# A change to a kernel

A Trainium2 kernel in Tile for eight cores. Each change is traced through the code before it is run; then its result is given, and at the end why.

## The reference

~~~python
import numpy as np
import jax
import jax.numpy as jnp
def _softmax(x, axis=-1):
    return jax.nn.softmax(x, axis=axis)
def _gelu(x):
    return jax.nn.gelu(x, approximate=True)
def _silu(x):
    return jax.nn.silu(x)
def _sigmoid(x):
    return jax.nn.sigmoid(x)
def _layernorm(x, axis=-1, eps=1e-05):
    m = jnp.mean(x, axis=axis, keepdims=True)
    v = jnp.var(x, axis=axis, keepdims=True)
    return (x - m) / jnp.sqrt(v + eps)
def _scatter_add(tgt, idx, src, axis=0):
    return tgt.at[idx].add(src)
def _segment_sum(src, seg, n):
    return jax.ops.segment_sum(src, seg, n)
kernel_name = 'mk_prb_d1_jaxref_r8_c8433b'
def setup_float32(seed: int=0):
    np.random.seed(seed)
    _w = jnp.asarray
    def _L0_attn_setup():
        import jax, jax.numpy as jnp
        import numpy as np
        import math
        B, SEQ, DIM, HEADS = (1, 256, 256, 8)
        L_INIT = 0.8 - 0.6 * math.exp(-0.3 * 1)
        EPS = 1e-06
        key = jax.random.key(0)
        ks = jax.random.split(key, 9)
        x = jax.random.normal(ks[0], (B, SEQ, DIM), jnp.float32)
        l_q1 = jax.random.normal(ks[1], (HEADS,), jnp.float32) * 0.1
        l_k1 = jax.random.normal(ks[2], (HEADS,), jnp.float32) * 0.1
        l_q2 = jax.random.normal(ks[3], (HEADS,), jnp.float32) * 0.1
        l_k2 = jax.random.normal(ks[4], (HEADS,), jnp.float32) * 0.1
        s = 1.0 / math.sqrt(DIM)
        wq = jax.random.normal(ks[5], (2 * DIM, DIM), jnp.float32) * s
        wk = jax.random.normal(ks[6], (2 * DIM, DIM), jnp.float32) * s
        wv = jax.random.normal(ks[7], (DIM, DIM), jnp.float32) * s
        wo = jax.random.normal(ks[8], (DIM, DIM), jnp.float32) * s
        return {'x': x, 'l_q1': l_q1, 'l_k1': l_k1, 'l_q2': l_q2, 'l_k2': l_k2, 'wq': wq, 'wk': wk, 'wv': wv, 'wo': wo}
    _L0_attn_in = _L0_attn_setup()
    def _L0_ffn_setup():
        import jax, jax.numpy as jnp
        import numpy as np
        TOP_K = 4
        key = jax.random.key(0)
        ks = jax.random.split(key, 8)
        B, S, D, E, H, HS = (2, 256, 256, 16, 128, 512)
        scaled = lambda k, shape, fan: jax.random.normal(k, shape, jnp.float32) * fan ** (-0.5)
        return {'x': jax.random.normal(ks[0], (B, S, D), jnp.float32), 'w_router': scaled(ks[1], (D, E), D), 'we1': scaled(ks[2], (E, D, H), D), 'we3': scaled(ks[3], (E, D, H), D), 'we2': scaled(ks[4], (E, H, D), H), 'ws1': scaled(ks[5], (D, HS), D), 'ws3': scaled(ks[6], (D, HS), D), 'ws2': scaled(ks[7], (HS, D), HS)}
    _L0_ffn_in = _L0_ffn_setup()
    _d = {'L0_attn_x': _L0_attn_in['x'], 'L0_attn_l_q1': _L0_attn_in['l_q1'], 'L0_attn_l_k1': _L0_attn_in['l_k1'], 'L0_attn_l_q2': _L0_attn_in['l_q2'], 'L0_attn_l_k2': _L0_attn_in['l_k2'], 'L0_attn_wq': _L0_attn_in['wq'], 'L0_attn_wk': _L0_attn_in['wk'], 'L0_attn_wv': _L0_attn_in['wv'], 'L0_attn_wo': _L0_attn_in['wo'], 'L0_ffn_w_router': _L0_ffn_in['w_router'], 'L0_ffn_we1': _L0_ffn_in['we1'], 'L0_ffn_we3': _L0_ffn_in['we3'], 'L0_ffn_we2': _L0_ffn_in['we2'], 'L0_ffn_ws1': _L0_ffn_in['ws1'], 'L0_ffn_ws3': _L0_ffn_in['ws3'], 'L0_ffn_ws2': _L0_ffn_in['ws2']}
    _x0 = _d['L0_attn_x']
    _d['L0_attn_x'] = jax.random.normal(jax.random.fold_in(jax.random.key(0), 1), (4, 1024, 256), dtype=_x0.dtype)
    del _x0
    return _d
def reference_float32(L0_attn_x, L0_attn_l_q1, L0_attn_l_k1, L0_attn_l_q2, L0_attn_l_k2, L0_attn_wq, L0_attn_wk, L0_attn_wv, L0_attn_wo, L0_ffn_w_router, L0_ffn_we1, L0_ffn_we3, L0_ffn_we2, L0_ffn_ws1, L0_ffn_ws3, L0_ffn_ws2):
    def _L0_attn_ref(x, l_q1, l_k1, l_q2, l_k2, wq, wk, wv, wo):
        import jax, jax.numpy as jnp
        import numpy as np
        import math
        B, SEQ, DIM, HEADS = (1, 256, 256, 8)
        L_INIT = 0.8 - 0.6 * math.exp(-0.3 * 1)
        EPS = 1e-06
        b, s, d = x.shape
        nh = HEADS
        lmbda = jnp.exp(jnp.sum(l_q1 * l_k1)) - jnp.exp(jnp.sum(l_q2 * l_k2)) + L_INIT
        q = jnp.einsum('bsd,od->bso', x, wq)
        k = jnp.einsum('bsd,od->bso', x, wk)
        v = jnp.einsum('bsd,od->bso', x, wv)
        def split_heads(t):
            return t.reshape(b, s, nh, -1).transpose(0, 2, 1, 3)
        q, k, v = map(split_heads, (q, k, v))
        def prep(t):
            dh = t.shape[-1] // 2
            t = t.reshape(b, nh, s, 2, dh)
            return t.transpose(0, 1, 3, 2, 4).reshape(b, nh * 2, s, dh)
        q, k = (prep(q), prep(k))
        dh = q.shape[-1]
        scores = jnp.einsum('bhqd,bhkd->bhqk', q, k) / math.sqrt(dh)
        causal = jnp.triu(jnp.full((s, s), -jnp.inf, dtype=scores.dtype), 1)
        attn = jax.nn.softmax((scores + causal[None, None]).astype(jnp.float32), axis=-1).astype(scores.dtype)
        attn = attn[:, :nh] - attn[:, nh:] * lmbda
        out = jnp.einsum('bhqk,bhkd->bhqd', attn, v)
        dv = out.shape[-1]
        o = out.reshape(b, nh, s, nh, dv // nh)
        o32 = o.astype(jnp.float32)
        o = (o32 * jax.lax.rsqrt(jnp.mean(o32 * o32, axis=-1, keepdims=True) + EPS)).astype(o.dtype)
        o = o.reshape(b, nh, s, dv) * (1.0 - L_INIT)
        o = o.transpose(0, 2, 1, 3).reshape(b, s, nh * dv)
        return jnp.einsum('bsd,od->bso', o, wo)
    def _L0_ffn_ref(x, w_router, we1, we3, we2, ws1, ws3, ws2):
        import jax, jax.numpy as jnp
        import numpy as np
        TOP_K = 4
        B, S, D = x.shape
        T = B * S
        E = w_router.shape[1]
        xt = x.reshape(T, D)
        probs = jax.nn.softmax(xt @ w_router, axis=-1)
        top_w, top_i = jax.lax.top_k(probs, TOP_K)
        top_w = top_w / jnp.sum(top_w, axis=-1, keepdims=True)
        cw = jnp.zeros((T, E), xt.dtype).at[jnp.arange(T)[:, None], top_i].add(top_w)
        g = jax.nn.silu(jnp.einsum('td,edh->teh', xt, we1)) * jnp.einsum('td,edh->teh', xt, we3)
        g = g * cw[:, :, None]
        moe_out = jnp.einsum('teh,ehd->td', g, we2)
        shared = jax.nn.silu(xt @ ws1) * (xt @ ws3) @ ws2
        k = TOP_K
        out = shared / (k + 1) + moe_out * (k / (k + 1))
        return out.reshape(B, S, D)
    x = L0_attn_x
    xn = _layernorm(x, axis=-1)
    x = x + _L0_attn_ref(xn, L0_attn_l_q1, L0_attn_l_k1, L0_attn_l_q2, L0_attn_l_k2, L0_attn_wq, L0_attn_wk, L0_attn_wv, L0_attn_wo) + _L0_ffn_ref(xn, L0_ffn_w_router, L0_ffn_we1, L0_ffn_we3, L0_ffn_we2, L0_ffn_ws1, L0_ffn_ws3, L0_ffn_ws2)
    return x
_drawn_inputs = setup_float32
def setup_float32(seed=0):
    import zlib
    import numpy as np
    out = dict(_drawn_inputs(seed))
    spreads = {}
    factors = {'L0_attn_l_k2': 8.0}
    for name, (base, spread) in spreads.items():
        noise = np.random.default_rng([zlib.crc32(name.encode()), seed]).standard_normal(out[name].shape)
        drawn = base * np.exp(spread * noise) if base else spread * noise
        out[name] = jnp.asarray(drawn.astype(out[name].dtype))
    for name, factor in factors.items():
        out[name] = (out[name] * factor).astype(out[name].dtype)
    return out
def setup_inputs():
    return {k: jnp.asarray(v).astype(jnp.bfloat16) for k, v in setup_float32(0).items()}
def reference(**inputs):
    out = reference_float32(**{k: v.astype(jnp.float32) for k, v in inputs.items()})
    return jax.tree.map(lambda v: v.astype(jnp.bfloat16), out)
~~~

## The kernel

This version passes the check below. Parts that the changes do not touch are left out, as marked.

~~~python
import math
import ml_dtypes
import numpy as np
import concourse.bass as bass
import concourse.tile as tile
from concourse import mybir
BF = mybir.dt.bfloat16
F32 = mybir.dt.float32
ALU = mybir.AluOpType
ACT = mybir.ActivationFunctionType
AX = mybir.AxisListType
PSUM = bass.MemoryType.PSUM
L_INIT = 0.8 - 0.6 * math.exp(-0.3 * 1)
def input_shard_spec():
    return {"L0_attn_x": (("core_a", "core_b"), None, None)}
def kernel(tc, ins, outs):
    nc = tc.nc
    out = outs[0]
    x = ins["L0_attn_x"]
    wq, wk, wv, wo = (ins["L0_attn_" + n] for n in ("wq", "wk", "wv", "wo"))
    w_r, we1, we3, we2, ws1, ws3, ws2 = (
        ins["L0_ffn_" + n] for n in ("w_router", "we1", "we3", "we2", "ws1", "ws3", "ws2")
# ... lines 23 to 27 left out
    with contextlib.ExitStack() as es:
        cst = es.enter_context(tc.tile_pool(name="cst", bufs=1))
        wrk = es.enter_context(tc.tile_pool(name="wrk", bufs=2))
        ps2 = es.enter_context(tc.tile_pool(name="ps2", bufs=2, space=PSUM))
        ps1 = es.enter_context(tc.tile_pool(name="ps1", bufs=1, space=PSUM))
        drm = es.enter_context(tc.tile_pool(name="drm", bufs=1, space=bass.MemoryType.DRAM))
        E_ = mybir.EngineType
        es.enter_context(
            tc.manual_schedule(engines={E_.PE, E_.Activation, E_.DVE, E_.Pool, E_.SP})
        )
        warm = cst.tile([128, 512], BF, name="warm")
        nc.vector.memset(warm[:], 1.0)
        x_all = cst.tile([128, 8, 256], BF, name="x_all")
        xv = x.rearrange("o (k p) d -> p (o k) d", p=128)
        ident = cst.tile([128, 128], BF, name="ident")
        w_sb = {n: cst.tile([128, k, 256], BF, name="w" + n) for n, k in (("k", 2), ("q", 2), ("v", 1))}
        w_sb["o"] = cst.tile([128, 2, 2, 128], BF, name="wo")
        x_own = cst.tile([128, 4, 256], BF, name="x_own")
        wr_sb = cst.tile([128, 2, 16], BF, name="wr_sb")
        lv = cst.tile([128, 4, 8], BF, name="lv")
        w1s = cst.tile([128, 2, 512], BF, name="w1s")
        w3s = cst.tile([128, 2, 512], BF, name="w3s")
        w1 = [cst.tile([128, 4, 2, 128], BF, name=f"w1_{g}") for g in range(4)]
        w3 = [cst.tile([128, 4, 2, 128], BF, name=f"w3_{g}") for g in range(4)]
        w2 = cst.tile([128, 20, 256], BF, name="w2")
# ... lines 53 to 60 left out
        sqd = cst.tile([128, 1], F32, name="sqd")
# ... lines 62 to 97 left out
        ones = cst.tile([128, 128], BF, name="ones")
        nc.gpsimd.memset(ones[:], 1.0)
        V = cst.tile([128, 8, 4, 33], BF, name="V")
        nc.gpsimd.memset(V[:, :, :, 32:33], 1.0)
        lp = cst.tile([128, 2, 8], F32, name="lp")
        epl = cst.tile([128, 1], F32, name="epl")
        nc.gpsimd.memset(epl[:], 1e-5)
        pw = ps1.tile([128, 512], F32, name="pw", tag="acc")
        for _ in range(7):
            nc.tensor.matmul(pw[:], lhsT=warm[:, 0:128], rhs=warm[:], start=True, stop=True)
        def tr_into(pt, srcs):
            for i, s in enumerate(srcs):
                nc.tensor.transpose(pt[:, i], s, ident[:])
        mv = cst.tile([128, 8, 2], F32, name="mv")
        rs = cst.tile([128, 8], F32, name="rs")
        nm = cst.tile([128, 8], F32, name="nm")
        nmr = cst.tile([128, 8], F32, name="nmr")
        xn = cst.tile([128, 8, 256], BF, name="xn")
        TG = ((0, 2), (2, 4), (4, 8))
        xnT = [cst.tile([128, 2, b1 - b0, 128], BF, name=f"xnT{b0}") for b0, b1 in TG]
        ve = cst.tile([128, 8], F32, name="ve")
        sd = cst.tile([128, 8], F32, name="sd")
        sts = cst.tile([128, 8, 6], F32, name="sts")
        def bn(i0, n):
            for i in range(i0, i0 + n):
                nc.vector.bn_stats(out=sts[:, i], in_=x_all[:, i])
                if i > i0:
                    nc.vector.bn_aggr(out=mv[:, i - 1], in_=sts[:, i - 1])
            nc.vector.bn_aggr(out=mv[:, i0 + n - 1], in_=sts[:, i0 + n - 1])
        def ln_a(b0, b1, root=True):
            hs = slice(b0, b1)
            nc.vector.tensor_scalar(out=ve[:, hs], in0=mv[:, hs, 1], scalar1=1e-5, scalar2=None, op0=ALU.add)
            if root:
                nc.scalar.activation(out=sd[:, hs], in_=ve[:, hs], func=ACT.Sqrt)
            nc.vector.tensor_scalar(out=nm[:, hs], in0=mv[:, hs, 0], scalar1=-1.0, scalar2=None, op0=ALU.mult)
        def ln_b(b0, b1):
            hs = slice(b0, b1)
            nc.vector.reciprocal(out=rs[:, hs], in_=sd[:, hs])
            nc.vector.tensor_tensor(out=nmr[:, hs], in0=nm[:, hs], in1=rs[:, hs], op=ALU.mult)
        sx = cst.tile([128, 4], F32, name="sx")
        ss = cst.tile([128, 4], F32, name="ss")
        jk = cst.tile([128, 256], BF, name="jk")
        def stat_sum():
            for i in range(4):
                nc.scalar.activation(out=jk[:], in_=x_all[:, 4 + i], func=ACT.Copy, accum_out=sx[:, i : i + 1])
            nc.gpsimd.tensor_scalar(out=nm[:, 4:8], in0=sx[:], scalar1=-1.0 / 256, scalar2=None, op0=ALU.mult)
        def stat_sq(i):
            nc.scalar.activation(
                out=jk[:], in_=x_all[:, 4 + i], func=ACT.Square, bias=nm[:, 4 + i : 5 + i],
                accum_out=ss[:, i : i + 1],
            )
        def xn_(i, eng):
            eng.tensor_scalar(
                out=xn[:, i], in0=x_all[:, i], scalar1=rs[:, i : i + 1], scalar2=nmr[:, i : i + 1],
                op0=ALU.mult, op1=ALU.add,
            )
        def xn_tr(t, tag):
            b0, b1 = TG[t]
            pt = ps1.tile([128, 2 * (b1 - b0), 128], BF, name="pxt", tag=tag, bufs=3 if tag == "h" else 1)
            tr_into(pt, [xn[:, i, c::2] for i in range(b0, b1) for c in range(2)])
            return lambda ev: ev(
                out=xnT[t][:].rearrange("p c k t -> p k c t"), in_=pt[:].rearrange("p (k c) t -> p k c t", c=2)
            )
# ... lines 161 to 176 left out
        wkT = cst.tile([128, 2, 2, 128], BF, name="wkT")
        wqT = cst.tile([128, 2, 2, 128], BF, name="wqT")
        wvT = cst.tile([128, 2, 128], BF, name="wvT")
        woT = cst.tile([128, 2, 2, 128], BF, name="woT")
        xn_tr(0, "h")(nc.vector.tensor_copy)
        pkt = ps2.tile([128, 2, 8, 128], BF, name="pkt", tag="S")
# ... lines 183 to 187 left out
        QT = cst.tile([128, 2, 1024], BF, name="QT")
        KT = cst.tile([128, 2, 1024], BF, name="KT")
        def proj(n, t, js, tag):
            dst, wT = (KT, wkT) if n == "k" else (QT, wqT)
            b0, b1 = TG[t]
            nt = (b1 - b0) * 128
            pk = ps1.tile([128, len(js), nt], F32, name="pk", tag=tag, bufs=3 if tag == "h" else 1)
            for j in js:
                for c in range(2):
                    nc.tensor.matmul(
                        pk[:, j - js[0]], lhsT=wT[:, c, j], rhs=xnT[t][:, c].rearrange("p k t -> p (k t)"),
                        start=(c == 0), stop=(c == 1),
                    )
            return lambda ev: ev(out=dst[:, js[0] : js[-1] + 1, b0 * 128 : b1 * 128], in_=pk[:])
        def proj_v(t, tag):
            b0, b1 = TG[t]
            pv = ps1.tile([128, b1 - b0, 128], F32, name="pv", tag=tag, bufs=3 if tag == "h" else 1)
            for i in range(b1 - b0):
                for c in range(2):
                    nc.tensor.matmul(pv[:, i], lhsT=xnT[t][:, c, i], rhs=wvT[:, c], start=(c == 0), stop=(c == 1))
            return lambda ev: ev(
                out=V[:, b0:b1, :, 0:32], in_=pv[:].rearrange("p i (h d) -> p i h d", d=32)
            )
# ... lines 211 to 216 left out
        xnO = [cst.tile([128, 2, 2, 128], BF, name=f"xnO{g}") for g in range(2)]
        def own(t):
            g, i0 = ((0, 0), (0, 1), (1, 0))[t]
            n = (1, 1, 2)[t]
            nc.vector.tensor_copy(
                out=xnO[g][:, :, i0 : i0 + n].unsqueeze(3),
                in_=xnT[t][:].rearrange("p c (i s) t -> p c i s t", s=2)[:, :, :, bass.ds(parv, 1), :],
            )
        G = [[cst.tile([128, 256], BF, name=f"G{e}_{g}") for g in range(2)] for e in range(20)]
        cwb = {(h, g): cst.tile([128, 8, 256], BF, name=f"cwb{h}_{g}") for g in range(2) for h in range(2)}
        def ffn_h(e, g, hp=None):
            if hp is None:
                hp = ps1.tile([128, 2, 256], F32, name="hp", tag="h", bufs=3)
            xo_ = xnO[g][:].rearrange("p c k t -> p c (k t)")
            for i, (w, ws) in enumerate(((w1, w1s), (w3, w3s))):
                for c in range(2):
                    lw = ws[:, c, e * 128 : e * 128 + 128] if e < 4 else w[(e - 4) // 4][:, (e - 4) % 4, c]
                    nc.tensor.matmul(hp[:, i], lhsT=lw, rhs=xo_[:, c], start=(c == 0), stop=(c == 1))
            return hp
        g0s = {}
        def ffn_act(e, g, hp, silu=False):
            th = wrk.tile([128, 256], BF, name="th", bufs=6)
            a = th if silu else wrk.tile([128, 256], BF, name="a", bufs=6)
            def s0():
                if silu:
                    nc.scalar.activation(out=th[:], in_=hp[:, 0], func=ACT.Silu)
                else:
                    nc.scalar.activation(out=th[:], in_=hp[:, 0], func=ACT.Tanh, scale=0.5)
            def s1():
                if not silu:
                    nc.vector.scalar_tensor_tensor(
                        out=a[:], in0=th[:], scalar=1.0, in1=hp[:, 0], op0=ALU.add, op1=ALU.mult
                    )
            def s2():
                if e < 4:
                    nc.vector.scalar_tensor_tensor(
                        out=G[e][g][:], in0=a[:], scalar=0.1, in1=hp[:, 1], op0=ALU.mult, op1=ALU.mult
                    )
                    return
                g0 = wrk.tile([128, 256], BF, name="g0", bufs=12)
                g0s[e, g] = g0
                if silu:
                    nc.vector.scalar_tensor_tensor(
                        out=g0[:], in0=a[:], scalar=2.0, in1=hp[:, 1], op0=ALU.mult, op1=ALU.mult
                    )
                else:
                    nc.vector.tensor_tensor(out=g0[:], in0=a[:], in1=hp[:, 1], op=ALU.mult)
            def s3():
                nc.gpsimd.tensor_tensor(
                    out=G[e][g][:], in0=g0s[e, g][:], in1=cwb[(e - 4) // 8, g][:, (e - 4) % 8],
                    op=ALU.mult,
                )
            return s0, s1, s2, s3
        cs = cst.tile([128, 16], F32, name="cs")
        lg = cst.tile([128, 4, 16], F32, name="lg")
        mx = cst.tile([128, 4, 8], F32, name="mx")
        msk = cst.tile([128, 4, 16], F32, name="msk")
        ex = cst.tile([128, 4, 16], F32, name="ex")
        den = cst.tile([128, 4], F32, name="den")
        rd = cst.tile([128, 4], F32, name="rd")
        cw = cst.tile([128, 4, 16], BF, name="cw")
        cwT = cst.tile([16, 512], BF, name="cwT")
        cwd = drm.tile([16, 512], BF, name="cwd")
        xoT = cst.tile([128, 2, 4, 128], BF, name="xoT")
        nmO = cst.tile([128, 2, 4], F32, name="nmO")
        ls = cst.tile([128, 2], F32, name="ls")
        le = cst.tile([128, 2], F32, name="le")
        nlam = cst.tile([128, 1], F32, name="nlam")
        def lam_a():
            for i in range(2):
                nc.vector.tensor_tensor(out=lp[:, i], in0=lv[:, 2 * i], in1=lv[:, 2 * i + 1], op=ALU.mult)
            nc.vector.tensor_reduce(out=ls[:], in_=lp[:], axis=AX.X, op=ALU.add)
        def lam_e():
            nc.scalar.activation(out=le[:], in_=ls[:], func=ACT.Exp)
        def lam_b():
            nc.vector.tensor_tensor(out=nlam[:], in0=le[:, 1:2], in1=le[:, 0:1], op=ALU.subtract)
            nc.vector.tensor_scalar(out=nlam[:], in0=nlam[:], scalar1=-L_INIT, scalar2=None, op0=ALU.add)
        def f_xotr():
            pto = ps1.tile([128, 8, 128], BF, name="pto", tag="h", bufs=3)
            tr_into(pto, [x_own[:, b, c::2] for c in range(2) for b in range(4)])
            return lambda: nc.vector.tensor_copy(out=xoT[:].rearrange("p c b t -> p (c b) t"), in_=pto[:])
        def f_logits():
            pl = ps1.tile([128, 5, 16], F32, name="pl", tag="h", bufs=3)
# ... lines 300 to 304 left out
            def ev():
                for t, sx in ((0, nm), (1, rs)):
                    nc.vector.tensor_copy(
                        out=nmO[:, t].unsqueeze(2),
                        in_=sx[:].rearrange("p (i s) -> p i s", s=2)[:, :, bass.ds(parv, 1)],
                    )
                nc.vector.tensor_copy(out=cs[:], in_=pl[:, 4])
                for b in range(4):
                    nc.vector.scalar_tensor_tensor(
                        out=lg[:, b], in0=cs[:], scalar=nmO[:, 0, b : b + 1], in1=pl[:, b], op0=ALU.mult, op1=ALU.add
                    )
# ... lines 316 to 337 left out
        def f_cwtr():
            pc = ps1.tile([16, 4, 128], BF, name="pc", tag="h", bufs=3)
            for b in range(4):
                nc.tensor.transpose(pc[:, b], cw[:, b], ident[:])
            def ev():
                nc.vector.tensor_copy(out=cwT[:], in_=pc[:].rearrange("e b t -> e (b t)"))
                nc.sync.dma_start(out=cwd[:], in_=cwT[:])
                for (h, g), t in cwb.items():
                    nc.sync.dma_start(
                        out=t[:],
                        in_=cwd[8 * h : 8 * h + 8, 256 * g : 256 * g + 256].unsqueeze(0).to_broadcast([128, 8, 256]),
                    )
            return ev
        def f_wotr():
            pt = ps1.tile([128, 4, 128], BF, name="ptwo", tag="h", bufs=3)
            tr_into(pt, [w_sb["o"][:, k, c] for k in range(2) for c in range(2)])
            return lambda: nc.vector.tensor_copy(out=woT[:].rearrange("p k c m -> p (k c) m"), in_=pt[:])
# ... lines 355 to 357 left out
        NR = len(rounds)
        P = {}
        SU = {}
        def s_round(r):
            U = [ps2.tile([128, 2, 512], F32, name="S", tag="S") for _ in range(2)]
            SU[r] = U
            for it, (qb, kb) in enumerate(rounds[r]):
                for c in range(2):
                    for rt in range(4):
                        nc.tensor.matmul(
                            U[rt // 2][:, rt % 2, (it * 2 + c) * 128 : (it * 2 + c + 1) * 128],
                            lhsT=KT[32 * rt : 32 * rt + 32, c, kb * 128 : kb * 128 + 128],
                            rhs=QT[32 * rt : 32 * rt + 32, c, qb * 128 : qb * 128 + 128],
                            start=True, stop=True,
                        )
        def exp_unit(r, u):
            Pt = wrk.tile([128, 2, 4, 128], BF, name=f"P{u}", bufs=5)
            P[r, u] = Pt
            nc.scalar.activation(
                out=Pt[:], in_=SU[r][u][:].rearrange("p i (c q) -> p i c q", q=128), func=ACT.Exp, scale=sc
            )
        def mask(r, u, it):
            Pt = P[r, u]
            nc.gpsimd.affine_select(
                out=Pt[:, :, 2 * it : 2 * it + 2], in_=Pt[:, :, 2 * it : 2 * it + 2],
                pattern=[[0, 2], [0, 2], [1, 128]], base=0, channel_multiplier=-1,
                compare_op=ALU.is_ge, fill=0.0,
            )
        accs = {}
        def pv_item(r, it):
            qb, kb = rounds[r][it]
            if kb == 0:
                accs[qb] = ps1.tile([128, 512], F32, name="acc", tag="acc")
            acc = accs[qb]
            for rt in range(4):
                for c in range(2):
                    s = 4 * c + rt
                    nc.tensor.matmul(
                        acc[:, 33 * s : 33 * s + 33], lhsT=P[r, rt // 2][:, rt % 2, 2 * it + c], rhs=V[:, kb, rt],
                        start=(kb == 0 and rt == 0 and c == 0), stop=(kb == qb), skip_group_check=True,
                    )
        o_all = cst.tile([128, 8, 128], F32, name="o_all")
        sq_all = cst.tile([128, 8, 128], F32, name="sq_all")
        o2_all = cst.tile([128, 8, 128], BF, name="o2_all")
        oT_own = {}
        oT_snd = {}
        rall = cst.tile([128, 8, 8], F32, name="rall")
        def post(qb):
            av = accs[qb][:, 0:264].rearrange("p (s d) -> p s d", d=33)
            r_ = rall[:, qb]
            r2 = wrk.tile([128, 4], F32, name="r2", bufs=3)
            a2 = wrk.tile([128, 2, 4, 32], F32, name="a2", bufs=3)
# ... lines 410 to 425 left out
        def rms(q0, q1):
# ... lines 427 to 429 left out
            ms = cst.tile([128, ng], F32, name=f"ms{q0}")
            y = cst.tile([128, ng], F32, name=f"y{q0}")
            yi = y[:].bitcast(mybir.dt.int32)
            t = cst.tile([128, ng], F32, name=f"t{q0}")
# ... lines 434 to 459 left out
        def otr(q0, q1):
            n = (q1 - q0) // 2
            pt = ps1.tile([128, n, 2, 128], BF, name="pto2", tag="h", bufs=3)
            tr_into(pt[:].rearrange("p n h t -> p (n h) t"), [o2_all[:, q] for q in range(q0, q1)])
            own_ = cst.tile([128, n, 128], BF, name=f"oTown{q0}")
# ... lines 465 to 469 left out
            def send():
                nc.vector.tensor_copy(
                    out=snd[:, 0 : n * 128].rearrange("p (n t) -> p n t", t=128).unsqueeze(2),
                    in_=pt[:, :, bass.ds(1 - parv, 1)],
                )
            def trig():
                cs_ = cc.sems[0 if q0 == 0 else 1]
                inc = cc.remote_dma_broadcast_einops(
                    ex_[:], snd[:], remote_sem=cs_, repeat="R p f -> S p R f",
                )
                cc.wait_inc(cs_, inc, acquire=[ex_[:]])
            def keep():
                nc.vector.tensor_copy(out=own_[:].unsqueeze(2), in_=pt[:, :, bass.ds(parv, 1)])
            return send, trig, keep
        exch = [cst.tile([128, 8, 384 if i == 0 else 129], BF, name=f"exch{i}") for i in range(2)]
        every = [cst.tile([128, 8, 256], BF, name=f"every{b}") for b in range(4)]
        snds = {0: cst.tile([128, 384], BF, name="snd0"), 6: cst.tile([128, 129], BF, name="snd6")}
        ypart = [[], []]
        ybase = [cst.tile([128, 2, 256], F32, name=f"ybase{g}") for g in range(2)]
        ycur = {}
        def f_ypart(g, e0, e1, first, last):
            def f():
                if first:
                    ycur[g] = ps1.tile([128, 2, 256], F32, name="yp", tag="h", bufs=3)
# ... lines 494 to 500 left out
                if last:
                    k = len(ypart[g])
                    sb = cst.tile([128, 2, 256], F32, name=f"yp{g}_{k}")
                    ypart[g].append(sb)
                    other = x_own[:, 2 * g : 2 * g + 2] if k == 0 else ybase[g][:]
                    def add():
                        nc.gpsimd.tensor_tensor(out=ybase[g][:], in0=sb[:], in1=other, op=ALU.add)
                    return (lambda: nc.scalar.copy(out=sb[:], in_=yp[:])), add
            return f
        ov = out.rearrange("n (i s p) d -> n p s i d", i=4, s=2)
        Yt = {}
        def y_mm(b, e0, e1, first):
            g, h = b // 2, b % 2
            if first:
                if g == 0:
                    Yt[b] = ps1.tile([128, 256], F32, name=f"Y{b}", tag="h", bufs=3)
                else:
                    if "y" not in Yt:
                        Yt["y"] = ps2.tile([128, 2, 512], F32, name="Yt", tag="S")
                    Yt[b] = Yt["y"][:, b - 2, 0:256]
            for e in range(e0, e1):
                nc.tensor.matmul(
                    Yt[b][:], lhsT=G[e][g][:, h * 128 : h * 128 + 128], rhs=w2[:, e],
                    start=(first and e == e0), stop=False, skip_group_check=True,
                )
        def wo_mm(b):
            for k in range(2):
                lh = oT_own[b] if k == 0 else oT_snd[b][:, bass.ds(peer, 1)].rearrange("p o t -> p (o t)")
                nc.tensor.matmul(
                    Yt[b][:], lhsT=lh, rhs=woT[:, k].rearrange("p c m -> p (c m)"),
                    start=False, stop=(k == 1), skip_group_check=True,
                )
        def store(b):
            g, h = b // 2, b % 2
            res = cst.tile([128, 256], BF, name=f"res{b}")
            def add():
                nc.vector.tensor_tensor(
                    out=res[:], in0=Yt[b][:], in1=ybase[0][:, h] if g == 0 else x_own[:, b], op=ALU.add
                )
            def trig():
                inc = cc.remote_dma_broadcast_einops(
                    every[b][:], res[:], remote_sem=cc.sems[4 + b], repeat="R p f -> S p R f"
                )
                cc.wait_inc(cc.sems[4 + b], inc, acquire=[every[b][:]])
                for n in range(2):
                    nc.sync.dma_start(out=ov[:, :, n, b].rearrange("n p d -> p n d"), in_=every[b][:, n::2])
            return add, trig
        ops = []
        class Op:
            def __init__(self, eng, dur, fn, deps=(), prio=5.0, take=None, free=None, ext=0.0, rel=0.0):
                self.eng, self.dur, self.fn, self.prio = eng, dur, fn, prio
                self.deps = [d for d in deps if d is not None]
                self.take, self.free, self.ext, self.rel = take, free or [], ext, rel
                self.end = None
                self.n = len(ops)
                ops.append(self)
        RING = {"h": 3, "acc": 1, "hx": 2}
        box = {}
        def put(key, f):
            def run():
                box[key] = f()
            return run
        def call(key, i, *a):
            return lambda: box[key][i](*a) if i is not None else box[key](*a)
        rS, rE, rM, rPV, rPost, rFirst = {}, {}, {}, {}, {}, {}
        def simple(key, pe, pe_dur, ev_eng, ev_dur, deps, prio):
            p = Op("PE", pe_dur, put(key, pe), deps, prio, take="h")
            e = Op(ev_eng, ev_dur, call(key, None, {"DVE": vcp, "ACT": acp}[ev_eng]), [p], 0.5, free=[p])
            return e
        xnop = [Op("Pool", 0.53, lambda i=i: xn_(i, nc.gpsimd), (), 2.0) for i in range(4, 8)]
        K1 = simple("k1", lambda: proj("k", 1, (0, 1), "h"), 0.55, "DVE", 0.6, (), 0.1)
        Q1 = simple("q1", lambda: proj("q", 1, (0, 1), "h"), 0.55, "DVE", 0.6, (), 0.2)
        V0 = simple("v0", lambda: proj_v(0, "h"), 0.3, "DVE", 0.33, (), 0.3)
        V1 = simple("v1", lambda: proj_v(1, "h"), 0.3, "DVE", 0.33, (), 0.4)
        X2 = simple("x2", lambda: xn_tr(2, "h"), 0.5, "DVE", 0.6, xnop, 1.4)
        K2 = [simple(f"k2{j}", lambda j=j: proj("k", 2, (j,), "h"), 0.53, "DVE", 0.6, [X2], 1.9) for j in range(2)]
        Q2 = [simple(f"q2{j}", lambda j=j: proj("q", 2, (j,), "h"), 0.53, "ACT", 0.48, [X2], 1.9) for j in range(2)]
        V2 = simple("v2", lambda: proj_v(2, "h"), 0.53, "ACT", 0.5, [X2], 1.95)
        own_ = [Op("DVE", 0.14, lambda: own(0), (), 1.0), Op("DVE", 0.14, lambda: own(1), (), 1.0),
                Op("DVE", 0.2, lambda: own(2), [X2], 1.3)]
        lm = Op("DVE", 0.3, lambda: lam_a(), (), 0.6)
        lm = Op("ACT", 0.1, lambda: lam_e(), [lm], 0.6)
        lm = Op("DVE", 0.25, lambda: lam_b(), [lm], 0.6)
        wo_p = Op("PE", 0.27, put("wot", f_wotr), (), 3.1, take="h", rel=11.6)
        wo_t = Op("DVE", 0.33, call("wot", None), [wo_p], 2.0, free=[wo_p])
        prevS = None
        for r in range(NR):
# ... lines 588 to 601 left out
            for it, (qb, kb) in enumerate(rounds[r]):
                dep = [rE[r, 0], rE[r, 1], V0, V1, lm] + [rM.get((r, u, it)) for u in range(2)]
                if kb >= 4:
                    dep.append(V2)
                if (r, it) != (0, 0):
                    dep.append(rPV[r, 0] if it else rPV[r - 1, 1])
                rPV[r, it] = p = Op(
                    "PE", 0.2, lambda r=r, it=it: pv_item(r, it), dep, 0.8, take="acc" if kb == 0 else None
                )
                if kb == 0:
                    first_pv = p
                if qb == kb:
                    last = p
                    ch = []
                    for k in range(6):
                        def go(qb=qb, k=k):
                            if k == 0:
                                box["post", qb] = post(qb)
                            next(box["post", qb])()
                        eng = "DVE" if k < 4 or qb == 7 else "Pool"
                        last = Op(
                            eng, (0.12, 0.13, 0.2, 0.2, 0.41, 0.41)[k] if qb < 7 else 0.2, go, [last], 0.2 if qb < 7 else 0.1,
                            free=[first_pv] if k == 3 else None,
                        )
                        if k == 0:
                            rFirst[qb] = last
                    rPost[qb] = last
        def chain_rms(q0, q1, prio):
            last = None
            n = q1 - q0
            durs = [0.06 + 0.135 * n] + [0.1 + 0.025 * n] * 9 + [0.06 + 0.135 * n]
            gen = []
            for k in range(11):
                def go(k=k):
                    if k == 0:
                        gen.extend(rms(q0, q1))
                    gen[k]()
                big = n > 2 and k == 10
                last = Op("Pool" if big else "DVE", 1.7 if big else durs[k], go, [last] if last else [rPost[q] for q in range(q0, q1)], prio)
            return last
        def chain_otr(q0, q1, rdep, prio, extra=()):
            n = q1 - q0
            key = ("otr", q0)
            p = Op("PE", 0.07 * n, put(key, lambda: otr(q0, q1)), rdep, prio, take="h")
            snd = Op("DVE", 0.09 * n / 2 + 0.05, call(key, 0), [p], 0.1)
            ex = Op("Pool", 0.25, call(key, 1), [snd, *extra], 0.0, ext=3.6 if q0 == 0 else 2.6)
            keep = Op("DVE", 0.09 * n / 2 + 0.05, call(key, 2), [p, snd], 0.1, free=[p])
            return [ex, keep]
        r05 = chain_rms(0, 6, 0.85)
        oex0 = chain_otr(0, 6, [r05], 0.7)
        r6 = chain_rms(6, 7, 0.85)
        r7 = chain_rms(7, 8, 0.1)
        LO, HI = 1e-20, 1e20
        gl = cst.tile([128, 64], F32, name="gl")
        gi = cst.tile([128, 64], F32, name="gi")
        rv = rall[:].rearrange("p a b -> p (a b)")
        gd = Op("DVE", 0.08, lambda: nc.vector.tensor_scalar(
            out=gl[:], in0=rv, scalar1=LO, scalar2=None, op0=ALU.is_ge), [rFirst[7]], 0.3)
        gd = Op("DVE", 0.08, lambda: nc.vector.scalar_tensor_tensor(
            out=gi[:], in0=rv, scalar=HI, in1=gl[:], op0=ALU.is_le, op1=ALU.mult), [gd], 0.3)
        gd = Op("DVE", 0.08, lambda: nc.vector.tensor_reduce(
            out=snds[6][:, 128:129], in_=gi[:], axis=AX.X, op=ALU.min), [gd], 0.3)
        oex1 = chain_otr(6, 8, [r6, r7], 0.1, [gd])
        xo = Op("PE", 0.5, put("xotr", f_xotr), (), 0.6, take="h")
        xo = Op("DVE", 0.6, call("xotr", None), [xo], 0.6, free=[xo])
        lgp = Op("PE", 0.25, put("lg", f_logits), [xo], 0.6, take="h")
        last = Op("DVE", 0.9, call("lg", None), [lgp], 0.6, free=[lgp])
        rops = list(router_ops())
        for f in rops:
            if isinstance(f, tuple):
                last = Op("ACT", 0.15, f[1], [last], 0.7)
            else:
                last = Op("DVE", 0.1, f, [last], 0.3)
        cwp = Op("PE", 0.27, put("cwt", f_cwtr), [last], 0.9, take="h")
        cwc = Op("DVE", 0.33, call("cwt", None), [cwp], 0.3, free=[cwp], ext=4.5)
        hc = [(e, 0) for e in range(4)] + [(e, 1) for e in range(4)]
        hc += [(e, 0) for e in range(4, 20)] + [(e, 1) for e in range(4, 20)]
        rG, seq_a = {}, []
        NSILU = 4
        lastE = [rE[NR - 1, 0], rE[NR - 1, 1]]
        tanhs, silus = [], 0
        for k, (e, g) in enumerate(hc):
            late = k >= len(hc) - NSILU
            key = ("f", e, g)
            def pe(e=e, g=g, late=late, k=k):
                hp = None
                if late and k % 2:
                    if "h" not in Yt:
                        Yt["h"] = ps2.tile([128, 2, 512], F32, name="Yh", tag="S")
                    hp = Yt["h"][:, k // 2 % 2].rearrange("p (i t) -> p i t", i=2)
                hp = ffn_h(e, g, hp)
                return ffn_act(e, g, hp, late)
            hx = late and k % 2
            h = Op("PE", 0.53, put(key, pe), ([own_[2]] if g else own_[:2]) + (lastE if hx else []), 3.0 + 0.01 * k,
                   take="hx" if hx else "h", rel=0.6 if e < 4 else 2.8 + 2.4 * ((e - 4) // 4))
            dep = [h] + ([seq_a[k - 6][0]] if k >= 6 else [])
            if late:
                t = Op("ACT", 0.27 if silus else 1.6, call(key, 0), dep + (tanhs + lastE if not silus else []), 1.1)
                silus += 1
                a_ = t
            else:
                t = Op("ACT", 0.27, call(key, 0), dep, 0.9)
                tanhs.append(t)
                a_ = Op("DVE", 0.335, call(key, 1), [t] + ([seq_a[k - 6][1]] if k >= 6 else []), 1.0)
            m = [seq_a[k - 12][2]] if k >= 20 else []
            g_ = Op("DVE", 0.335, call(key, 2), [a_] + m, 0.4, free=[h])
            if e >= 4:
                w = Op("Pool", 0.62, call(key, 3), [g_, cwc], 1.0)
            else:
                w = g_
            rG[e, g] = w
            seq_a.append((a_, g_, w))
        prev = p2 = None
        for e0, em, e1 in ((0, 4, 8), (8, 12, 15)):
            p1 = Op("PE", 1.06, f_ypart(0, e0, em, True, False), [rG[e, 0] for e in range(e0, em)] + [p2], 2.0, take="h")
            p2 = Op(
                "PE", 0.265 * (e1 - em), put(("y", e0), f_ypart(0, em, e1, False, True)),
                [p1] + [rG[e, 0] for e in range(em, e1)], 2.0,
            )
            ev = Op("ACT", 0.48, call(("y", e0), 0), [p2], 0.8, free=[p1])
            prev = Op("Pool", 1.15, call(("y", e0), 1), [ev, prev], 1.5)
        def chain_store(b, dep, prio):
            add, trig = store(b)
            a_ = Op("DVE", 0.335, add, dep, prio, free=[yh[b]] if b < 2 else None)
            return Op("Pool", 0.3, trig, [a_], 0.1)
        yh = {}
        for b in range(2):
            dep = [rG[e, 0] for e in range(15, 20)] + oex0 + [wo_t, prev]
            yh[b] = Op(
                "PE", 0.95, lambda b=b: (y_mm(b, 15, 20, True), wo_mm(b)), dep, 2.2, take="h"
            )
            chain_store(b, [yh[b]], 0.9)
        yl = {}
        for b in (2, 3):
            yl[b] = None
            for e0 in range(0, 20, 2):
                yl[b] = Op(
                    "PE", 0.27, lambda b=b, e0=e0: y_mm(b, e0, e0 + 2, e0 == 0),
                    [yl[b]] + lastE + [rG[e, 1] for e in range(e0, e0 + 2)], 4.0 + 0.2 * b,
                )
            w = Op("PE", 0.27, lambda b=b: wo_mm(b), [yl[b], wo_t] + (oex0 if b == 2 else oex1), 0.2)
            chain_store(b, [w], 0.3)
        ORDER = [
            6, 27, 3, 32, 7, 8, 28, 0, 33, 230, 9, 1, 10, 29, 231, 4, 2, 34, 11, 35,
            12, 5, 36, 232, 13, 45, 37, 233, 46, 14, 16, 15, 47, 48, 22, 234, 17, 18, 23, 235,
            49, 58, 38, 236, 39, 19, 20, 237, 40, 238, 59, 41, 239, 24, 44, 42, 240, 25, 50, 26,
            241, 257, 60, 51, 61, 52, 242, 249, 53, 43, 243, 54, 258, 244, 71, 62, 250, 259, 57, 21,
            63, 55, 251, 64, 72, 260, 253, 56, 252, 269, 65, 245, 254, 66, 246, 73, 261, 67, 255, 68,
            256, 270, 69, 76, 262, 271, 247, 70, 77, 263, 74, 75, 248, 264, 286, 78, 272, 79, 30, 281,
            31, 287, 80, 89, 288, 282, 265, 90, 283, 81, 289, 82, 284, 277, 266, 83, 91, 84, 316, 267,
            85, 268, 317, 94, 86, 278, 318, 437, 87, 95, 279, 285, 319, 280, 290, 296, 96, 291, 320, 297,
            99, 88, 292, 298, 92, 93, 100, 293, 97, 299, 98, 294, 321, 300, 101, 306, 295, 322, 112, 103,
            307, 323, 438, 113, 102, 308, 324, 309, 325, 311, 114, 104, 310, 273, 105, 439, 106, 117, 107, 274,
            341, 440, 108, 118, 275, 111, 115, 276, 116, 312, 109, 301, 119, 313, 110, 314, 302, 122, 315, 342,
            303, 120, 121, 123, 343, 336, 304, 344, 326, 305, 124, 331, 125, 327, 135, 126, 332, 328, 337, 345,
            333, 136, 127, 329, 334, 441, 330, 338, 137, 128, 335, 129, 339, 351, 130, 340, 131, 140, 352, 134,
            132, 138, 141, 353, 139, 133, 442, 354, 186, 355, 142, 371, 356, 372, 187, 443, 145, 188, 373, 143,
            357, 144, 444, 189, 146, 346, 358, 374, 190, 347, 366, 375, 359, 147, 191, 401, 360, 348, 192, 367,
            158, 149, 349, 402, 150, 368, 361, 159, 350, 403, 369, 148, 404, 362, 381, 160, 193, 370, 363, 151,
            386, 194, 405, 364, 382, 163, 195, 387, 365, 383, 376, 164, 152, 384, 196, 153, 388, 391, 377, 154,
            165, 389, 155, 396, 378, 156, 392, 379, 168, 385, 397, 393, 161, 162, 169, 398, 166, 380, 197, 394,
            399, 167, 395, 411, 170, 198, 200, 406, 199, 157, 412, 173, 400, 407, 413, 171, 172, 174, 408, 390,
            416, 414, 409, 421, 415, 175, 201, 202, 429, 176, 203, 204, 417, 464, 177, 205, 430, 465, 418, 422,
            178, 410, 431, 179, 419, 466, 432, 448, 180, 206, 181, 207, 420, 182, 423, 445, 183, 424, 223, 184,
            224, 467, 185, 225, 468, 212, 469, 446, 425, 213, 449, 447, 451, 214, 208, 450, 426, 215, 452, 209,
            216, 453, 210, 217, 454, 211, 455, 218, 427, 456, 219, 457, 428, 220, 458, 221, 433, 222, 459, 434,
            226, 470, 227, 471, 435, 228, 472, 229, 436, 460, 461, 473, 462, 463, 474, 475, 476,
        ]
        def slow(c2):
            def flat(t, dt=BF):
                return t[:].rearrange("p a b -> p (a b)").bitcast(dt) if dt != BF else t[:].rearrange("p a b -> p (a b)")
            sS, Pm = flat(cwb[0, 0], F32), flat(cwb[1, 0], F32)
            v01, v11 = flat(cwb[0, 1]), flat(cwb[1, 1])
            A, AT = v01[:, 0:1024], v01[:, 1024:2048]
            own_, snd, res = v11[:, 0:512], v11[:, 512:1024], v11[:, 1024:2048]
            ms, y, t = flat(w1s, F32)[:, 0:256], flat(w1s, F32)[:, 256:512], flat(w3s, F32)[:, 0:256]
            st_ = flat(w3s, F32)[:, 256:260]
            W = ps1.tile([128, 512], F32, name="gw", tag="h", bufs=3)
            Wb = W[:].bitcast(BF)
            for qb in range(8):
                nk = (qb + 1) * 128
                qs = slice(qb * 128, nk)
                for rt in range(4):
                    ph = slice(32 * rt, 32 * rt + 32)
                    for c in range(2):
                        for k0 in range(0, nk, 512):
                            k1 = min(nk, k0 + 512)
                            nc.tensor.matmul(
                                W[:, 0 : k1 - k0], lhsT=QT[ph, c, qs], rhs=KT[ph, c, k0:k1], start=True, stop=True
                            )
                            nc.vector.tensor_copy(out=sS[:, k0:k1], in_=W[:, 0 : k1 - k0])
                        nc.gpsimd.affine_select(
                            out=sS[:, qs], in_=sS[:, qs], pattern=[[-1, 128]], base=0, channel_multiplier=1,
                            compare_op=ALU.is_ge, fill=-3e38,
                        )
                        nc.vector.tensor_reduce(out=st_[:, 0:1], in_=sS[:, 0:nk], axis=AX.X, op=ALU.max)
                        nc.vector.tensor_scalar(
                            out=sS[:, 0:nk], in0=sS[:, 0:nk], scalar1=st_[:, 0:1], scalar2=None, op0=ALU.subtract
                        )
                        nc.scalar.activation(out=Pm[:, 0:nk], in_=sS[:, 0:nk], func=ACT.Exp, scale=sc)
                        nc.vector.tensor_reduce(out=st_[:, 1:2], in_=Pm[:, 0:nk], axis=AX.X, op=ALU.add)
                        nc.vector.reciprocal(out=st_[:, 2:3], in_=st_[:, 1:2])
                        if c == 0:
                            nc.vector.tensor_scalar(
                                out=A[:, 0:nk], in0=Pm[:, 0:nk], scalar1=st_[:, 2:3], scalar2=None, op0=ALU.mult
                            )
                        else:
                            nc.vector.tensor_tensor(out=st_[:, 3:4], in0=st_[:, 2:3], in1=nlam[:], op=ALU.mult)
                            nc.vector.scalar_tensor_tensor(
                                out=A[:, 0:nk], in0=Pm[:, 0:nk], scalar=st_[:, 3:4], in1=A[:, 0:nk],
                                op0=ALU.mult, op1=ALU.add,
                            )
                    for kb in range(qb + 1):
                        ks = slice(kb * 128, kb * 128 + 128)
                        nc.tensor.transpose(Wb[:, ks], A[:, ks], ident[:])
                    nc.vector.tensor_copy(out=AT[:, 0:nk], in_=Wb[:, 0:nk])
                    for kb in range(qb + 1):
                        nc.tensor.matmul(
                            W[:, 0:32], lhsT=AT[:, kb * 128 : kb * 128 + 128], rhs=V[:, kb, rt, 0:32],
                            start=(kb == 0), stop=(kb == qb),
                        )
                    nc.vector.tensor_copy(out=o_all[:, qb, 32 * rt : 32 * rt + 32], in_=W[:, 0:32])
                nc.vector.tensor_tensor(out=sq_all[:, qb], in0=o_all[:, qb], in1=o_all[:, qb], op=ALU.mult)
            o4 = o_all[:].rearrange("p h (g k) -> p (h g) k", k=4)
            nc.vector.tensor_reduce(
                out=ms, in_=sq_all[:].rearrange("p h (g k) -> p (h g) k", k=4), axis=AX.X, op=ALU.add
            )
            for f in newton(ms, y.bitcast(mybir.dt.int32), y, t):
                f()
            nc.vector.tensor_tensor(
                out=o2_all[:].rearrange("p h (g k) -> p (h g) k", k=4), in0=o4,
                in1=y.unsqueeze(2).to_broadcast([128, 256, 4]), op=ALU.mult,
            )
            tr_into(Wb.rearrange("p (q t) -> p q t", t=128), [o2_all[:, q] for q in range(8)])
            Wq = Wb.rearrange("p (n h t) -> p n h t", n=4, h=2)
            v4 = [v_.rearrange("p (n t) -> p n t", n=4) for v_ in (snd, own_)]
            nc.vector.tensor_copy(out=v4[0].unsqueeze(2), in_=Wq[:, :, bass.ds(1 - parv, 1)])
# ... lines 839 to 846 left out
            for b in range(4):
                g, h = b // 2, b % 2
                Yt[b] = W[:, 0:256]
                e0 = 15 if g == 0 else 0
                for e in range(e0, 20):
# ... lines 852 to 871 left out
        flag = cst.tile([1, 1], mybir.dt.int32, name="flag")
        cnt = cst.tile([1, 1], F32, name="cnt")
        with tc.collective(replica_groups=[list(range(8))], shared_outs=shared, sems=8) as cc:
            for k in ORDER:
                ops[k].fn()
            pf = ps1.tile([1, 8], F32, name="pf", tag="h", bufs=3)
# ... lines 878 to 880 left out
        bad = nc.values_load(
            flag[:], engines=(E_.PE, E_.Activation, E_.DVE, E_.Pool), min_val=0, max_val=1
        )
        with tc.If(bad > 0):
# ... lines 885 to 887 left out
~~~

## The check

Each version is built for the chip and then run in the instruction-level simulator with its race detector on. The run must end, and the outputs must be finite and agree with the reference within bounds. A version can fail by a data race, a semaphore race, a deadlock, NaN or inf, wrong values, a read of memory that it has not written, or a refusal by the build. The simulator fills memory that was never written with NaN and refuses most reads of bytes that still belong to an earlier tile. Tile gives a tile its slot at its first write; tiles of one tag take their slots in the order in which the code first writes them, while other ready work may be reordered; a deadlock over slots is found when the kernel is built. The race detector takes semaphore waits and drains, with what follows from them, as order. Queue order serves between TensorE's matmuls and transposes, except in the row-tile case below; on another engine it does not order a compute instruction's write after an earlier compute instruction's read, whatever the distance. It also counts as data races, when nothing orders them, two engines on one PSUM bank and 32-partition quadrant, reads included; two matmuls from different row tiles of one tiling mode into one bank and quadrant; and two Pool instructions in which different Q7 cores both read or both write the same 16 partitions, the cores being counted from each operand's start partition. A wait on an engine's compute instruction covers its earlier compute instructions. Most reads of SBUF or PSUM bytes last written under another tensor's name are refused, padding included.

## Change 1, to the kernel above

~~~diff
--- before.py
+++ after.py
@@ -677,7 +677,8 @@
         hc = [(e, 0) for e in range(4)] + [(e, 1) for e in range(4)]
         hc += [(e, 0) for e in range(4, 20)] + [(e, 1) for e in range(4, 20)]
         rG, seq_a = {}, []
-        NSILU = 4
+        NSILU = 10
+        bank, hfree = {}, [0, 1]
         lastE = [rE[NR - 1, 0], rE[NR - 1, 1]]
         tanhs, silus = [], 0
         for k, (e, g) in enumerate(hc):
@@ -688,7 +689,8 @@
                 if late and k % 2:
                     if "h" not in Yt:
                         Yt["h"] = ps2.tile([128, 2, 512], F32, name="Yh", tag="S")
-                    hp = Yt["h"][:, k // 2 % 2].rearrange("p (i t) -> p i t", i=2)
+                    bank[k] = hfree.pop(0)
+                    hp = Yt["h"][:, bank[k]].rearrange("p (i t) -> p i t", i=2)
                 hp = ffn_h(e, g, hp)
                 return ffn_act(e, g, hp, late)
             hx = late and k % 2
@@ -704,7 +706,11 @@
                 tanhs.append(t)
                 a_ = Op("DVE", 0.335, call(key, 1), [t] + ([seq_a[k - 6][1]] if k >= 6 else []), 1.0)
             m = [seq_a[k - 12][2]] if k >= 20 else []
-            g_ = Op("DVE", 0.335, call(key, 2), [a_] + m, 0.4, free=[h])
+            def go(key=key, k=k):
+                box[key][2]()
+                if k in bank:
+                    hfree.append(bank[k])
+            g_ = Op("DVE", 0.335, go, [a_] + m, 0.4, free=[h])
             if e >= 4:
                 w = Op("Pool", 0.62, call(key, 3), [g_, cwc], 1.0)
             else:
@@ -742,30 +748,30 @@
             w = Op("PE", 0.27, lambda b=b: wo_mm(b), [yl[b], wo_t] + (oex0 if b == 2 else oex1), 0.2)
             chain_store(b, [w], 0.3)
         ORDER = [
-            6, 27, 3, 32, 7, 8, 28, 0, 33, 230, 9, 1, 10, 29, 231, 4, 2, 34, 11, 35,
-            12, 5, 36, 232, 13, 45, 37, 233, 46, 14, 16, 15, 47, 48, 22, 234, 17, 18, 23, 235,
-            49, 58, 38, 236, 39, 19, 20, 237, 40, 238, 59, 41, 239, 24, 44, 42, 240, 25, 50, 26,
-            241, 257, 60, 51, 61, 52, 242, 249, 53, 43, 243, 54, 258, 244, 71, 62, 250, 259, 57, 21,
-            63, 55, 251, 64, 72, 260, 253, 56, 252, 269, 65, 245, 254, 66, 246, 73, 261, 67, 255, 68,
-            256, 270, 69, 76, 262, 271, 247, 70, 77, 263, 74, 75, 248, 264, 286, 78, 272, 79, 30, 281,
-            31, 287, 80, 89, 288, 282, 265, 90, 283, 81, 289, 82, 284, 277, 266, 83, 91, 84, 316, 267,
-            85, 268, 317, 94, 86, 278, 318, 437, 87, 95, 279, 285, 319, 280, 290, 296, 96, 291, 320, 297,
-            99, 88, 292, 298, 92, 93, 100, 293, 97, 299, 98, 294, 321, 300, 101, 306, 295, 322, 112, 103,
-            307, 323, 438, 113, 102, 308, 324, 309, 325, 311, 114, 104, 310, 273, 105, 439, 106, 117, 107, 274,
-            341, 440, 108, 118, 275, 111, 115, 276, 116, 312, 109, 301, 119, 313, 110, 314, 302, 122, 315, 342,
-            303, 120, 121, 123, 343, 336, 304, 344, 326, 305, 124, 331, 125, 327, 135, 126, 332, 328, 337, 345,
-            333, 136, 127, 329, 334, 441, 330, 338, 137, 128, 335, 129, 339, 351, 130, 340, 131, 140, 352, 134,
-            132, 138, 141, 353, 139, 133, 442, 354, 186, 355, 142, 371, 356, 372, 187, 443, 145, 188, 373, 143,
-            357, 144, 444, 189, 146, 346, 358, 374, 190, 347, 366, 375, 359, 147, 191, 401, 360, 348, 192, 367,
-            158, 149, 349, 402, 150, 368, 361, 159, 350, 403, 369, 148, 404, 362, 381, 160, 193, 370, 363, 151,
-            386, 194, 405, 364, 382, 163, 195, 387, 365, 383, 376, 164, 152, 384, 196, 153, 388, 391, 377, 154,
-            165, 389, 155, 396, 378, 156, 392, 379, 168, 385, 397, 393, 161, 162, 169, 398, 166, 380, 197, 394,
-            399, 167, 395, 411, 170, 198, 200, 406, 199, 157, 412, 173, 400, 407, 413, 171, 172, 174, 408, 390,
-            416, 414, 409, 421, 415, 175, 201, 202, 429, 176, 203, 204, 417, 464, 177, 205, 430, 465, 418, 422,
-            178, 410, 431, 179, 419, 466, 432, 448, 180, 206, 181, 207, 420, 182, 423, 445, 183, 424, 223, 184,
-            224, 467, 185, 225, 468, 212, 469, 446, 425, 213, 449, 447, 451, 214, 208, 450, 426, 215, 452, 209,
-            216, 453, 210, 217, 454, 211, 455, 218, 427, 456, 219, 457, 428, 220, 458, 221, 433, 222, 459, 434,
-            226, 470, 227, 471, 435, 228, 472, 229, 436, 460, 461, 473, 462, 463, 474, 475, 476,
+            32, 6, 25, 2, 33, 27, 4, 24, 0, 7, 249, 28, 34, 35, 29, 5, 8, 3, 250, 9,
+            45, 36, 251, 10, 46, 1, 252, 257, 11, 230, 258, 48, 37, 47, 281, 259, 38, 260, 282, 39,
+            58, 49, 231, 12, 59, 283, 232, 13, 60, 61, 40, 20, 26, 41, 233, 44, 42, 21, 71, 62,
+            50, 284, 16, 72, 43, 51, 234, 22, 235, 17, 73, 265, 236, 52, 237, 18, 53, 238, 266, 54,
+            76, 239, 19, 267, 55, 57, 63, 240, 77, 268, 56, 30, 14, 31, 241, 78, 79, 273, 242, 15,
+            64, 274, 65, 89, 80, 243, 23, 66, 275, 301, 90, 67, 244, 269, 68, 276, 69, 74, 245, 302,
+            291, 246, 91, 70, 303, 75, 81, 304, 82, 292, 94, 270, 83, 247, 84, 293, 95, 85, 294, 86,
+            261, 248, 96, 87, 271, 253, 88, 272, 262, 99, 254, 263, 296, 100, 255, 92, 264, 93, 256, 97,
+            297, 98, 102, 286, 101, 298, 311, 299, 287, 112, 103, 312, 288, 326, 113, 313, 104, 289, 295, 314,
+            306, 327, 105, 300, 114, 328, 277, 106, 305, 329, 278, 107, 117, 315, 108, 331, 279, 118, 109, 280,
+            111, 115, 285, 116, 307, 431, 119, 110, 308, 330, 309, 332, 122, 310, 333, 120, 121, 123, 290, 334,
+            316, 335, 336, 317, 124, 432, 125, 318, 319, 337, 320, 135, 433, 338, 321, 126, 339, 136, 435, 340,
+            322, 434, 137, 127, 323, 361, 128, 324, 129, 362, 140, 325, 130, 346, 131, 141, 363, 132, 134, 138,
+            364, 139, 133, 347, 436, 142, 365, 186, 356, 437, 348, 145, 357, 187, 143, 438, 144, 146, 349, 341,
+            188, 358, 351, 189, 147, 350, 359, 190, 148, 371, 191, 352, 158, 342, 149, 192, 353, 150, 159, 360,
+            193, 151, 354, 152, 194, 376, 355, 160, 153, 195, 154, 196, 343, 377, 155, 163, 344, 372, 161, 378,
+            162, 164, 373, 399, 379, 156, 374, 197, 165, 345, 366, 198, 157, 400, 375, 200, 168, 367, 401, 166,
+            167, 169, 199, 368, 381, 402, 201, 369, 407, 380, 202, 382, 203, 170, 423, 204, 370, 383, 205, 384,
+            424, 173, 206, 408, 385, 425, 171, 172, 174, 207, 409, 391, 426, 208, 386, 209, 410, 210, 175, 442,
+            211, 176, 387, 177, 411, 392, 388, 443, 178, 179, 389, 458, 444, 180, 403, 390, 181, 223, 412, 445,
+            182, 404, 446, 393, 447, 183, 394, 448, 224, 184, 449, 225, 185, 439, 405, 212, 406, 413, 427, 213,
+            414, 214, 440, 395, 428, 215, 441, 216, 459, 396, 217, 460, 429, 461, 218, 397, 419, 430, 219, 462,
+            220, 398, 420, 415, 221, 222, 421, 226, 416, 450, 422, 227, 463, 417, 464, 229, 465, 228, 418, 451,
+            452, 453, 454, 455, 466, 456, 467, 457, 468, 469, 470,
         ]
         def slow(c2):
             def flat(t, dt=BF):
~~~

### Trace

1. Hunks in order.
   - `NSILU = 10` widens `late` from k=36..39 to k=30..39, and `bank, hfree = {}, [0, 1]` is new. Touched: `th`/`a` tags, `Yh` (tag "S"), tag "h".
   - `bank[k] = hfree.pop(0)` picks the `Yh` bank, formerly `k // 2 % 2`.
   - `go` replaces `call(key, 2)` and returns the bank to `hfree`.
   - `ORDER` is rewritten, so every ring tag sees a new order.

2. Numbering. hc ops start at 249. k=0..7 make 4 ops each (32), k=8..29 make 5 (110), and k=30..39 make 4 (40), for 182 in all. The `f_ypart` ops therefore start at 431, `yh` at 439, and `yl` at 445 (b=2) and 458 (b=3); the last op is 470, so there are 471. ORDER has 23 rows of 20 plus 11, which is 471, ending at 470. The old total was 477, and six tiles each lose their `s1` op, so the counts agree.

3. Can `hfree.pop(0)` meet an empty list, or hand out a bank still being read? The hx tiles are k=31, 33, 35, 37, 39, with h ops 395, 403, 411, 419, 427 and g ops 397, 405, 413, 421, 429. ORDER gives:
   - 411 pops 0 and 403 pops 1.
   - 405 returns 1 and 413 returns 0.
   - 427 pops 1 and 395 pops 0.
   - 429 returns 1 and 397 returns 0.
   - 419 pops 1 and 421 returns it.

   The list is never empty at a pop. Each reuse is traced after the old reader, so the write-after-read is a normal tracked dependency within one tile. `go` binds `key=key, k=k`, and `bank[k]` is set when the h op runs, ahead of its g op.

4. Inside a bank, `hp[:, 0]` finishes c=0,1 before `hp[:, 1]` issues `start=True`. The Trainium skill says a first matmul clears only written-bits of the bank, not data, and nothing accumulates into `hp[:, 0]` afterwards. ACT reads `hp[:, 0]`, then DVE reads `hp[:, 1]` only after `th`, so those two engines do not meet on the bank.

5. Does `Yh` get a slot of tag "S"? The rounds fill 32..185, and the last round is S=173, exps 174 and 175. ORDER has 173, 174, 175, then 411. The second S tile, `Yt["y"]`, starts at 458, also after 175. Two tiles fill two slots. Earlier rounds place each S after the previous two exps: 34 before 45, 47 before 58, 101 before 112, 142 before 145, 170 before 173. Row-tile score matmuls in the old slots are separated from `Yh` writes by the exp reads.

6. `th`, bufs=6. For late k, `a_ = t`, so `seq_a[k - 6][0]` for k=36..39 names the Silu itself, not the DVE reader of `th`. Does ORDER over-fill the ring? The late write order is k=32, 25, 28, 38, 34, 29, 30, 35, 33, 39, 31, 37, 36. Six places back: 30 follows 32 (reader 401, done), 35 follows 25 (368), 33 follows 28 (383), 39 follows 38 (425), 31 follows 34 (409), 37 follows 29 (388), 36 follows 30 (393). Every reader stands earlier in ORDER, so the weak dependency does no harm here.

7. `a` is now written by fewer tiles. For `g0`, bufs=12, `m` requires w of k-12, so each residue mod 12 has at most one live tile. Before cwc (248) only 284, 304 and 294 are pending; the backlog reaches about six before 295, 300, 305 drain it. Twelve slots are ample.

8. Tag "h", bufs=3, walked through ORDER:
   - Start: 6, 4; 7 frees; 249; 5 frees; 8.
   - Then 257, 230, 281 are three; 260 and 231 free before 12 and 232.
   - Router part: 269, 291, 247 are three; 294 frees before 261, 248 before 253, 272 before 296.
   - Middle: 306, 331, 431; 309 and 334 free before 316 and 336; 433 frees 431 before 321; 435 comes with 321 and 361, and 324 frees before 346.
   - Then 435, 346, 356; 437 frees before 341; 341, 351, 371; 354 frees before 376; 344 frees 341 before 399; 379 and 374 free before 197 and 366.
   - Late: 381, 407, 423; 384, 425, 409 free; 391, 386, 442; 443, 389, 393 free; 439 to 440; 415 and 226.

   The count never exceeds three.

9. Are values written before they are read?
   - `xn_` ops 2, 0, 3, 1 precede 12; 13 precedes 14, 16, 18, 20, 22 and 26.
   - 7 and 5 precede 45, which needs query block 2.
   - 19 and 21 precede 89; 15 and 17 precede 99; 23 precedes 104.
   - 26 precedes the first g=1 tile, 265; 24 and 25 precede 249's use complete.
   - Correction: 25 comes before 24, and both precede 249.
   - Op 25 (`own(1)`) now runs very early; it has no deps, and `Q1`, which reads the same `xnT`, headed the old ORDER. Part of that writer's code is left out.

10. Accumulator ring "acc" (one slot): 41 before 44, 54 before 57, 68 before 74, 86 before 92, 108 before 111, 131 before 134, 155 before 161. The `P` tiles (5 each): exp 90 follows 44, 95 follows 57, 113 follows 75, 136 follows 98, 159 follows 121. All stand.

11. Output sums. Op 432 follows 285, 290, 295, 300; 435 follows 305, 310, 315, 320; 436 follows 325, 330, 335. 442 follows 199, 200, 438 and 360. For `yl`, 449 follows 390, 450 follows 398, 453 follows 422, 454 follows 430. 458 (b=3) runs before 445, so it allocates `Yt["y"]`; both start on separate 2 KiB banks.

12. Collective order changes: 199, 444 (b=1), 441 (b=0), 228, 457, 470. Each store has its own `cc.sems[4 + b]` and `every[b]`, and all cores run one ORDER. 226 follows 211 and 222; 228 follows 225 and 227; 468 follows both 228 and 229.

13. Values. The Tanh path gives (tanh(x/2)+1)·x = 2·silu(x); the Silu path multiplies by `scalar=2.0`, so the `cwb` scale still fits. All late e are 10..19, hence never the `e < 4` arm. Silus 424 and 408 run among Tanh 382 and 387. The Trainium skill says a load is placed before each activation that needs another set, so this costs time only.

14. Weighing. Riskiest is bank reuse by 427 and 395 in `Yh`, closed by `hfree.append(bank[k])` being reached at 405 and 413 first. The `th` dependency is weaker than intended but met by this ORDER. No failing step emerged; the residue is the left-out code under a new order. Forecast: it should pass.

Verdict before the run: it passes the check (chance of passing: 87 in 100).

### Result

The version passed the check.

## Why change 1 passed

A near version gave wrong values:

~~~text
AssertionError: relative error 5.091168e-02 > 2e-2
assert 0.05091167663985304 < 0.02
~~~

From that version to this one:

~~~diff
--- before.py
+++ after.py
@@ -679,4 +679,5 @@
         rG, seq_a = {}, []
         NSILU = 10
+        bank, hfree = {}, [0, 1]
         lastE = [rE[NR - 1, 0], rE[NR - 1, 1]]
         tanhs, silus = [], 0
@@ -689,5 +690,6 @@
                     if "h" not in Yt:
                         Yt["h"] = ps2.tile([128, 2, 512], F32, name="Yh", tag="S")
-                    hp = Yt["h"][:, k // 2 % 2].rearrange("p (i t) -> p i t", i=2)
+                    bank[k] = hfree.pop(0)
+                    hp = Yt["h"][:, bank[k]].rearrange("p (i t) -> p i t", i=2)
                 hp = ffn_h(e, g, hp)
                 return ffn_act(e, g, hp, late)
@@ -705,5 +707,9 @@
                 a_ = Op("DVE", 0.335, call(key, 1), [t] + ([seq_a[k - 6][1]] if k >= 6 else []), 1.0)
             m = [seq_a[k - 12][2]] if k >= 20 else []
-            g_ = Op("DVE", 0.335, call(key, 2), [a_] + m, 0.4, free=[h])
+            def go(key=key, k=k):
+                box[key][2]()
+                if k in bank:
+                    hfree.append(bank[k])
+            g_ = Op("DVE", 0.335, go, [a_] + m, 0.4, free=[h])
             if e >= 4:
                 w = Op("Pool", 0.62, call(key, 3), [g_, cwc], 1.0)
~~~

The easiest place to break is reuse of the two halves of `Yh`. Rule, from the code: `RING` allows two "hx" tiles in flight, but that is only a count and names no bank. `ORDER` issues the h ops as 411, 403, 427, 395, 419 (k = 35, 33, 39, 31, 37), not by k. `bank[k] = hfree.pop(0)` gives banks 0, 1, 1, 0, 1. Each reuse follows the freeing `hfree.append(bank[k])`: 405 before 427, 413 before 395, 429 before 419.

The near version has the same `ORDER` but picks `k // 2 % 2`, giving 1, 0, 1, 1, 0. There 395 rewrites bank 1 after 427, before 428 and 429 have read it. Those ops consume what 395 put there, so the Silu tile of e = 19, g = 1 is computed from the hidden values of e = 11, in bytes that are written and tracked. That fits the message: a finite relative error of 5.091168e-02. The message does not name the pair, but the recount finds only one clash, 427/395: 413 is issued before 427 and 405 before 419, and the lines that differ change nothing but the choice of bank.

With `NSILU = 4` only k = 37 and 39 used `Yh`, on banks 0 and 1, so the parity formula was safe in the passing kernel.

On a chip. No chip run of this version is shown, and a pass in the simulator leaves that open.

The trace in hindsight. Step 3 decided it: it walked the pops and returns in `ORDER` order and got the right banks; step 14 names the same reuse as riskiest. One false step: 7, "the backlog reaches about six". Before 295 the unconsumed `g0` tiles are those of 284, 304, 294, 299 and 289, which is five; 314 comes after 295. Twelve slots still suffice. Step 9 corrected its own order of 24 and 25. The block mapping in step 9 ("needs query block 2") and the round op numbers in steps 5 and 10 rest on left-out lines. The pass settles, for the simulator, step 14's doubt about left-out code under the new order; step 6's weaker `th` dependency held in this `ORDER`.

To carry over. When a hand-written issue order is replaced and more tiles share fixed buffer halves, list the writes in issue order and check that each half's last reader is issued before its next writer; a ring that only counts tiles does not ensure this.
